# A change to a kernel

A Trainium2 kernel in Tile. Each change is traced through the code before it is run; then its result is given, and at the end why.

## The inputs

From the reference program:

~~~python
kernel_name = 'mk_macaron_d1_jaxref_r8_1a96ea'
~~~

The reference program's inputs, by name, type and shape:

~~~text
L0_attn_x: float32 [2, 1024, 128]
L0_attn_W_dkv: float32 [128, 32]
L0_attn_W_uk: float32 [32, 512]
L0_attn_W_uv: float32 [32, 512]
L0_attn_W_dq: float32 [128, 64]
L0_attn_W_uq: float32 [64, 512]
L0_attn_W_qr: float32 [64, 256]
L0_attn_W_kr: float32 [128, 32]
L0_attn_W_out: float32 [512, 128]
L0_attn_idx_wq: float32 [128, 256]
L0_attn_idx_wk: float32 [128, 64]
L0_attn_idx_w: float32 [4]
L0_attn_raw_delta: float32 [16]
L0_ffn_w_qkv: float32 [128, 384]
L0_ffn_w_o: float32 [128, 128]
L0_ffn_g1: float32 [128]
L0_ffn_b1: float32 [128]
L0_ffn_wg: float32 [128, 8]
L0_ffn_w1: float32 [8, 128, 512]
L0_ffn_bb1: float32 [8, 512]
L0_ffn_w2: float32 [8, 512, 128]
L0_ffn_bb2: float32 [8, 128]
L0_ffn_g2: float32 [128]
L0_ffn_b2: float32 [128]
~~~

## The kernel

This version passes the check below. Parts that the changes do not touch are left out, as marked.

~~~python
import math
from contextlib import ExitStack
import numpy as np
import concourse.bass as bass
import concourse.tile as tile
from concourse import mybir
from concourse.bass import ds, ts
from concourse.masks import make_identity
from concourse._compat import with_exitstack
F32 = mybir.dt.float32
BF16 = mybir.dt.bfloat16
I32 = mybir.dt.int32
U32 = mybir.dt.uint32
AF = mybir.ActivationFunctionType
ALU = mybir.AluOpType
AX = mybir.AxisListType
P = 128
B, L, D = 2, 1024, 128
NT = L // P
FH, FD = 16, 8
E, FF = 8, 512
NBLK = 15
NG = 4
H = 8
LW, NR = 64, 32
WIN = 79
SEG = P + WIN
ROW = 64
NEG = -1.0e30
SCALE_F = 1.0 / math.sqrt(FD)
SCALE_A = 96.0 ** -0.5
_C = {}
def _consts():
    cols = []
    def put(name, a):
        a = np.asarray(a, np.float64).reshape(P, -1).astype(np.float32)
        _C[name] = (sum(c.shape[1] for c in cols), a.shape[1])
        cols.append(a)
# ... lines 39 to 69 left out
    put("io8k", np.broadcast_to(np.tile(np.arange(8) * 128.0, 8), (P, 64)))
# ... lines 71 to 74 left out
    cand = s[None, :] <= p[:, None] - LW
    fut = s[None, :] > np.maximum(p, 63)[:, None]
    put("f0", np.where(cand, 0.0, np.where(fut, -3.0e38, -3.3e38)))
    return np.concatenate(cols, 1)
_CST = _consts()
NC, NSET, NFST = _CST.shape[1], _C["set"][1], _C["first"][1]
@with_exitstack
def kernel_body(ctx: ExitStack, tc: tile.TileContext, x, W_dkv, W_uk, W_uv, W_dq, W_uq, W_qr, W_kr,
                        W_out, idx_wq, idx_wk, idx_w, raw_delta, w_qkv, w_o, g1, b1, wg, w1, bb1, w2, bb2,
                        g2, b2, cst, out, dbg=None):
    nc = tc.nc
    V, S, G, T, SP = nc.vector, nc.scalar, nc.gpsimd, nc.tensor, nc.sync
    def bc(ap, shape, *dims):
        for d_ in dims:
            ap = ap.unsqueeze(d_)
        return ap.broadcast_to(shape)
    def after(inst, last):
        tc.add_manual_dep(inst.ins, last.ins.name,
                          mybir.DependencyInfo(mybir.DependencyClass.Sync, mybir.DependencyReason.DATA), reason="group")
    c1 = ctx.enter_context(tc.tile_pool(name="c1", bufs=1))
    pb = ctx.enter_context(tc.tile_pool(name="pb", bufs=2))
    fa = ctx.enter_context(tc.tile_pool(name="fa", bufs=2))
    dr = ctx.enter_context(tc.tile_pool(name="dr", bufs=2, space=bass.MemoryType.DRAM))
    d1 = ctx.enter_context(tc.tile_pool(name="d1", bufs=1, space=bass.MemoryType.DRAM))
    ps = ctx.enter_context(tc.tile_pool(name="ps", bufs=2, space=bass.MemoryType.PSUM))
    TAG = {}
    KTB, QTB, GTB = 1, 2, 5
    BUFS = {"s": 2, "w": 1, "e": 1, "av": 1, "d": 2, "i": 1}
    state, turns = {"mid": False}, {}
    def free(tag, alone):
        if state["mid"]:
            return tag
        turns[tag] = turns.get(tag, -1) + 1
        return alone[turns[tag] % len(alone)]
    FT = "d"
    WT, XT = "dw", "i"
    PT = "i"
    ET = "e"
    EXPLN = "natural_log_exp_and_others"
    def bank(tag, dt=F32, n=512):
        tag = TAG.get(tag, tag)
        return ps.tile([P, n], dt, tag=tag, name="ps_" + tag, bufs=BUFS[tag])
    GROUPS = [[(0, 2, 1), (2, 2, 1), (4, 2, 1), (6, 2, 1)], [(0, 4, 0), (4, 4, 0)], [(0, 4, 0), (4, 4, 0)],
              [(0, 4, 0), (4, 2, 1), (6, 2, 1)]]
    ALL = [(a, t0, nt, dn) for a in range(4) for t0, nt, dn in GROUPS[a]]
    X = [pb.tile([P, NT, D], F32, tag="X", name=f"X{b}") for b in range(B)]
    def load_x(b, t0, nt):
        SP.dma_start(X[b][:, t0:t0 + nt, :], x[b, P * t0:P * (t0 + nt)].rearrange("(i p) d -> p i d", p=P))
    load_x(0, 0, 2)
    wqkv = fa.tile([P, 2 * D], F32, tag="hh", name="wqkv", bufs=1)
    S.dma_start(wqkv, w_qkv[:, 0:2 * D])
    first = fa.tile([P, 512], F32, tag="hp", name="first", bufs=1)
    S.dma_start(first[:, 0:NFST], cst[:, 0:NFST])
    C = c1.tile([P, NC - NSET], F32, name="C")
    def cc(name):
        o, n = _C[name]
        return C[:, o - NSET:o - NSET + n]
    idf = c1.tile([P, P], F32, name="idf")
    make_identity(nc, idf)
    idb = c1.tile([P, P], BF16, name="idb")
    kst = c1.tile([P, FH // 2, L], BF16, name="kst")
    qz = [[c1.tile([P, 4 * 512], BF16, name=f"qz{j}{n}") for n in range(2)] for j in range(2)]
    def quad(j, k, nt):
        return qz[j][k // 2 % 2][:, 0:4 * P * nt].rearrange("p (u t) -> p u t", u=4)
    onesr = fa.tile([2, L], BF16, tag="oT", name="onesr", bufs=1)
    V.memset(onesr, 1.0)
    zt = fa.tile([P, D], F32, tag="xbT", name="zt")
    V.memset(zt, 0.0)
    G.memset(kst, 0.0)
    for n in range(2):
        for j in range(2):
            (V if n == j == 0 else G).memset(qz[j][n], 0.0)
    S.preload_act_table_set(EXPLN)
    wqk = c1.tile([P, 2, D], F32, name="wqk")
    for k in range(2):
        V.tensor_copy(wqk[:, k, :].rearrange("p (j d m) -> p j d m", j=2, d=FD),
                      wqkv[:, ts(k, D)].rearrange("p (m j d) -> p j d m", j=2, d=FD))
    V.tensor_copy(idb, idf)
    zb = zt.bitcast(BF16)
    qD, kD = {}, {}
    def parts(t0, nt):
        if (t0, nt) not in qD:
            qD[t0, nt] = q_ = d1.tile([7, 2, FD, FH // 2, P * nt], BF16, name=f"qD{t0}{nt}")
            kD[t0, nt] = d1.tile([2, 48, FH // 2, P * nt], BF16, name=f"kD{t0}{nt}")
            SP.dma_start(q_[6].rearrange("j d m (a t) -> (j d m) a t", t=256), bc(zb[:, 0:256], [P, nt // 2, 256], 1))
        return qD[t0, nt], kD[t0, nt]
    diagb = c1.tile([P, P], BF16, name="diagb")
    trib = c1.tile([P, P], BF16, name="trib")
    diagt = c1.tile([P, P], BF16, name="diagt")
    oneb = c1.tile([P, P], BF16, name="oneb")
    wv = c1.tile([P, D], F32, name="wv")
    wo = c1.tile([P, D], F32, name="wo")
    wgs = c1.tile([P, E], F32, name="wgs")
    g1b, b1b, g2b, b2b = (c1.tile([P, D], F32, name=n) for n in ("g1b", "b1b", "g2b", "b2b"))
    iwb = c1.tile([P, 4], F32, name="iwb")
    eb1 = c1.tile([P, 4 * E], F32, name="eb1")
    eb2 = c1.tile([E, D], F32, name="eb2")
    VP = FH * 9
    Vt = [c1.tile([P, NT * VP + 23], F32, name=f"Vt{b}") for b in range(B)]
    xs = [[d1.tile([NBLK * P, D], F32, name=f"xs{b}{g}") for g in range(2)] for b in range(B)]
    ysl = [[d1.tile([NBLK * P, D], F32, name=f"ysl{b}{g}") for g in range(2)] for b in range(B)]
    def prepare_stream():
        for j in range(2):
            SP.dma_start(kst[64 * j + 48:64 * j + 50, :, :], bc(onesr, [2, FH // 2, L], 1))
        load_x(0, 2, 2)
        yield 2.5
        SP.dma_start(wv, w_qkv[:, 2 * D:3 * D])
        V.tensor_copy(diagb, first[:, 0:P])
        V.tensor_copy(trib, first[:, P:2 * P])
        V.tensor_copy(diagt, first[:, 2 * P:3 * P])
        G.memset(Vt[0], 1.0)
        yield 5.0
        load_x(0, 4, 4)
        SP.dma_start(wo, w_o)
        SP.dma_start(wgs, wg)
        for t_, src in ((g1b, g1), (b1b, b1), (g2b, g2), (b2b, b2), (iwb, idx_w)):
            SP.dma_start(t_, src.partition_broadcast(P))
        SP.dma_start(C, cst[:, NSET:NC])
        yield 5.0
        V.memset(oneb, 1.0)
        V.tensor_scalar(g2b, g2b, 0.5, None, ALU.mult)
        V.tensor_scalar(b2b, b2b, 0.5, None, ALU.mult)
        SP.dma_start(eb2, bb2)
        ebt = fa.tile([4 * E, P], F32, tag="xbT", name="ebt")
        SP.dma_start(ebt, bb1.rearrange("e (c p) -> (e c) p", p=P))
        pt = bank("i")
        T.transpose(pt[:, 0:4 * E], ebt, idf[0:4 * E, 0:4 * E])
        V.tensor_copy(eb1, pt[:, 0:4 * E])
        yield 10.0
        G.memset(Vt[1], 1.0)
        load_x(1, 0, 8)
        for b in range(B):
            for g in range(2):
                yield 20.0
                SP.dma_start(xs[b][g].rearrange("(k p) d -> p k d", p=P), bc(zt, [P, NBLK, D], 1))
    mgb = c1.tile([P, 2 * SEG], BF16, name="mgb")
    m0b = c1.tile([P, 2 * SEG], BF16, name="m0b")
    WA = c1.tile([P, 288], F32, name="WA")
    WB = c1.tile([P, 288], F32, name="WB")
    iwq = c1.tile([P, 256], F32, name="iwq")
    iwk = c1.tile([P, 2, 64], F32, name="iwk")
    Wvo = c1.tile([P, 2, D], F32, name="Wvo")
    ebs = c1.tile([3 * E, FF + D], BF16, name="ebs")
    tabs = {}
    RM = c1.tile([64, NR // 2, 2, 16], F32, name="RM")
    for nm, n in (("q", NT), ("l", NT)):
        tabs[nm] = (c1.tile([P, n, 16], F32, name="ct" + nm), c1.tile([P, n, 16], F32, name="st" + nm))
    def setup(su):
        bbt = su.tile([E, FF + D], F32, name="bbt")
        SP.dma_start(bbt[:, 0:FF], bb1)
        SP.dma_start(bbt[:, FF:FF + D], bb2)
        bsp = su.tile([E, 3, FF + D], BF16, name="bsp")
# ... lines 227 to 231 left out
        Cs = su.tile([P, NSET - NFST], F32, name="Cs")
        SP.dma_start(Cs, cst[:, NFST:NSET])
        def cs(name):
            o, n = _C[name]
            return Cs[:, o - NFST:o - NFST + n]
# ... lines 237 to 243 left out
        dlt = su.tile([P, 17], F32, name="dlt")
# ... lines 245 to 248 left out
        dl = su.tile([P, 17], F32, name="dl")
# ... lines 250 to 252 left out
        cd = su.tile([P, 17], F32, name="cd")
        sd = su.tile([P, 17], F32, name="sd")
        pih = su.tile([P, 1], F32, name="pih")
        V.memset(pih, math.pi)
        S.activation(sd, dl, AF.Sin, scale=-2.0 * math.pi, bias=pih)
        after(S.preload_act_table_set(EXPLN), S.activation(cd, dl, AF.Sin, scale=-math.pi))
# ... lines 259 to 261 left out
        va = su.tile([64, NR // 2, 2], F32, name="va")
        vb = su.tile([64, NR // 2, 2], F32, name="vb")
# ... lines 264 to 267 left out
        for nm, n in (("q", NT), ("l", NT)):
# ... lines 269 to 271 left out
            tm = su.tile([P, n, 16], F32, name="tm" + nm)
            tn = su.tile([P, n, 16], F32, name="tn" + nm)
# ... lines 274 to 279 left out
        wdq = su.tile([P, 64], F32, name="wdq")
        SP.dma_start(wdq, W_dq)
        wuq = su.tile([64, 512], F32, name="wuq")
        SP.dma_start(wuq, W_uq)
        wqr = su.tile([64, 512], F32, name="wqr")
        SP.dma_start(wqr[:, 0:256], W_qr)
        wuk = su.tile([32, 512], F32, name="wuk")
        SP.dma_start(wuk, W_uk)
        wuv = su.tile([32, 512], F32, name="wuv")
        SP.dma_start(wuv, W_uv)
        wou = su.tile([64, H, D], F32, name="wou")
# ... lines 291 to 293 left out
        wdqT = su.tile([64, P], F32, name="wdqT")
        S.copy(wdqT, pt[0:64, 0:P])
        uqT = su.tile([64, H, 64], F32, name="uqT")
# ... lines 297 to 300 left out
        ukT = su.tile([64, H, 32], F32, name="ukT")
        uvT = su.tile([64, H, 32], F32, name="uvT")
# ... lines 303 to 308 left out
        pt = bank("d")
        for h in range(H):
            T.matmul(pt[0:64, ts(h, 32)], uqT[:, h, :], ukT[:, h, :], start=True, stop=True)
        S.copy(wqr[:, 256:512], pt[0:64, 0:256])
        pt = bank("d")
        T.matmul(pt, wdqT, wqr, start=True, stop=True)
        S.copy(WA[:, 0:256], pt[:, 0:256])
        S.copy(WB[:, 0:256], pt[:, 256:512])
        pt = bank("d")
        for h in range(H):
            T.matmul(pt[ts(h % 4, 32), ts(h // 4, P)], uvT[:, h, :], wou[:, h, :], start=True, stop=True)
        S.copy(Wvo.rearrange("p a d -> p (a d)"), pt[:, 0:256])
    def norm(pairs, key, pool=fa):
        n = len(pairs)
        bs = pool.tile([P, 4, 6], F32, tag="bs" + key, name="bs", bufs=1)
        mv = pool.tile([P, 4, 2], F32, tag="mv" + key, name="mv", bufs=1)
        for k, (_, src) in enumerate(pairs):
            V.bn_stats(bs[:, k, :], src)
            V.bn_aggr(mv[:, k, :], bs[:, k, :])
        vr = pool.tile([P, 4], F32, tag="vr" + key, name="vr", bufs=1)[:, 0:n]
        y = pool.tile([P, 4], F32, tag="rs" + key, name="rs", bufs=1)[:, 0:n]
        t_ = pool.tile([P, 4], F32, tag="rt" + key, name="rt", bufs=1)[:, 0:n]
        V.tensor_scalar(vr, mv[:, 0:n, 1], 1e-5, None, ALU.add)
        V.tensor_scalar(y.bitcast(I32), vr.bitcast(I32), -0.5, 1597463007.0, ALU.mult, ALU.add)
        for _ in range(3):
            V.tensor_tensor(t_, y, y, ALU.mult)
            V.tensor_tensor(t_, t_, vr, ALU.mult)
            V.tensor_scalar(t_, t_, -0.5, 1.5, ALU.mult, ALU.add)
            V.tensor_tensor(y, y, t_, ALU.mult)
        for k, (dst, src) in enumerate(pairs):
            V.tensor_scalar(dst, src, mv[:, k, 0:1], y[:, k:k + 1], ALU.subtract, ALU.mult)
    def turned(dst, src, tag, n=4):
        pt_ = bank(tag)
        for i in range(n):
            T.transpose(pt_[:, ts(i, P)], src(i), idf)
        S.copy(dst[:, 0:P * n], pt_[:, 0:P * n])
    events, clock, pace = {}, [0.0], {}
    def mark(*ev):
        events[ev] = clock[0]
    def interleave(gens):
        live = [[0.0, k, g, None] for k, g in enumerate(gens)]
        while live:
            s = min((s for s in live if s[3] is None or s[3] in events),
                    key=lambda s: (max(s[0], events.get(s[3], 0.0)), s[1]))
            s[0] = clock[0] = max(s[0], events.get(s[3], 0.0))
            try:
                y = next(s[2])
            except StopIteration:
                live.remove(s)
                continue
            s[3] = y if isinstance(y, tuple) else None
            if s[3] is None:
                s[0] += y * pace.get(s[1], 1.0)
    class Attend:
        def __init__(self, a):
            self.a, self.b = a, a % 2
            self.h = pb.tile([P, NT, D], F32, tag="h", name=f"h{a}")
            self.on = {}
        def project(self, t0, nt):
            b, h, n = self.b, self.h, P * nt
            norm([(h[:, i, :], X[b][:, i, :]) for i in range(t0, t0 + nt)], "p")
            hT = fa.tile([P, 512], F32, tag="hT", name="hT", bufs=1)
            turned(hT, lambda i: h[:, t0 + i, :], PT, nt)
            yield 2.0
            qd_, kd_ = parts(t0, nt)
            for which in (1, 0):
                pp = bank(PT)
                T.matmul(pp[:, 0:n], wqk[:, which, :], hT[:, 0:n], start=True, stop=True)
                sp = fa.tile([P, 3, 512], BF16, tag="sp", name="sp", bufs=1)[:, :, 0:n]
                rr = fa.tile([P, 512], F32, tag="rr", name="rr", bufs=1)[:, 0:n]
                S.copy(sp[:, 0, :], pp[:, 0:n])
                V.tensor_tensor(rr, pp[:, 0:n], sp[:, 0, :], ALU.subtract)
                V.tensor_copy(sp[:, 1, :], rr)
                V.tensor_tensor(sp[:, 2, :], rr, sp[:, 1, :], ALU.subtract)
                for r0, c in ((0, 3), (24, 2), (40, 1)):
                    if which == 0:
                        dst = qd_[r0 // 8:r0 // 8 + c].rearrange("c j d m t -> (j d m) c t")
                        SP.dma_start(dst, bc(sp[:, 3 - c, :], [P, c, n], 1))
                        continue
                    for j in range(2):
                        dst = kd_[j, r0:r0 + 8 * c].rearrange("(c d) m t -> (d m) c t", c=c)
                        SP.dma_start(dst, sp[64 * j:64 * j + 64, 0:c, :])
                yield 2.0
            pv = bank(PT)
            for i in range(nt):
                T.matmul(pv[:, ts(i, P)], hT[:, ts(i, P)], wv, start=True, stop=True)
            S.copy(Vt[b][:, t0 * VP:(t0 + nt) * VP].rearrange("p (i h c) -> p i h c", i=nt, c=9)[:, :, :, 0:FD],
                   pv[:, 0:n].rearrange("p (i h d) -> p i h d", i=nt, d=FD))
            yield 1.5
        def keys(self, t0, nt, m0):
            for j in range(2):
                SP.dma_start(kst[64 * j:64 * j + 48, m0:m0 + 4, P * t0:P * (t0 + nt)], kD[t0, nt][j, :, m0:m0 + 4, :])
        def maxima(self, t0, nt, n_, k_):
            j, m0 = n_ % 2, 4 * (n_ // 2)
            q = quad(j, k_, nt)
            SP.dma_start(q[64 * j:64 * j + 56], qD[t0, nt][:, j, :, m0:m0 + 4, :])
            mx = fa.tile([P, 2, 4, 4], F32, tag="mx", name="mx")[:, :, :, 0:nt]
            for il in range(nt):
                i = t0 + il
                for k0 in range(0, P * (i + 1), 512):
                    n = min(512, P * (i + 1) - k0)
                    per = 512 // n if n != 384 else 1
                    for u0 in range(0, 4, per):
                        pm = bank("s")
                        for u in range(per):
                            diag = k0 + n == P * (i + 1)
                            T.matmul(pm[:, u * n:u * n + n], q[:, u0 + u, ts(il, P)], kst[:, m0 + u0 + u, k0:k0 + n],
                                     start=True, stop=not diag)
                            if diag:
                                T.matmul(pm[:, u * n + n - P:u * n + n], idb, diagb, start=False, stop=True)
                        V.tensor_reduce(mx[:, k0 // 512, u0:u0 + per, il],
                                        pm[:, 0:per * n].rearrange("p (u n) -> p u n", n=n), AX.X, ALU.max)
                        yield COST["mx"]
            self.tail = (t0, nt, j, q, mx)
        def settle(self, t0, nt, j, q, mx):
            m1 = mx[:, 0]
            if t0 + nt > 4:
                V.tensor_tensor(m1, m1, mx[:, 1], ALU.max)
            mm = fa.tile([P, 2, 16], BF16, tag="mm", name="mm")[:, :, 0:4 * nt]
            ma, mb_ = (mm[:, a, :].rearrange("p (u i) -> p u i", u=4) for a in range(2))
            V.tensor_scalar(ma, m1, -1.0, None, ALU.mult)
            V.scalar_tensor_tensor(mb_, m1, -1.0, ma, ALU.mult, ALU.subtract)
            pt_ = bank("s", BF16, 1024)
            for a in range(2):
                T.transpose(pt_[0:4 * nt, ts(a, P)], mm[:, a, :], idb)
            ms = fa.tile([16, 2, P], BF16, tag="ms", name="ms")
            V.tensor_copy(ms[0:4 * nt].rearrange("h a t -> h (a t)"), pt_[0:4 * nt, 0:2 * P])
            for a in range(2):
                r = 64 * j + 48 + a
                SP.dma_start(q[r:r + 1].rearrange("p u (i t) -> p (u i) t", t=P), ms[0:4 * nt, a, :])
        def weigh(self, t0, nt, n_, k_, before):
            j_, m0, N = n_ % 2, 4 * (n_ // 2), P * nt
            q = quad(j_, k_, nt)
            if t0 not in self.on:
                self.on[t0] = fa.tile([P, 4, FH, FD], F32, tag="on", name="on", bufs=2)
            on = self.on[t0][:, 0:nt]
            av = bank("av")
            nk = t0 + nt
            def values(j, off, prs, last):
                for u in range(4):
                    hh = 2 * (m0 + u) + j_
                    m_ = T.matmul(av[32 * u:32 * u + 32, off:N], Vt[self.b][:, VP * j + 9 * hh:VP * j + 9 * hh + 32], prs[u],
                                  start=(j == 0), stop=(j == nk - 1))
                    if u == 0:
                        after(m_, last)
            pend, m = None, 0
            for j in range(nk):
                off = max(0, j - t0) * P
                n = N - off
                per = 512 // n if n != 384 else 1
                prs = []
                for u0 in range(0, 4, per):
                    st = bank(free("w", WT))
                    for u in range(per):
                        T.matmul(st[:, u * n:(u + 1) * n], kst[:, m0 + u0 + u, ts(j, P)], q[:, u0 + u, off:N],
                                 start=True, stop=(j < t0))
                        if j >= t0:
                            T.matmul(st[:, u * n:u * n + P], idb, diagt, start=False, stop=True)
                    pr = fa.tile([P, 512], F32, tag="pr", name="pr", bufs=PRB)
# ... lines 468 to 470 left out
                    m += 1
                    if m == LAG and before:
                        before()
                    if pend and u0 + per >= min(4, per * SKEW):
                        values(*pend)
                        pend = None
# ... lines 477 to 481 left out
            oT = fa.tile([P, 512], F32, tag="oT", name="oT", bufs=OTB)
            S.copy(oT[:, 0:N], av[:, 0:N])
            def rest():
                po = bank(free("w", WT))
                for il in range(nt):
                    T.transpose(po[:, ts(il, P)], oT[:, ts(il, P)], idf)
                pv = po[:, 0:N].rearrange("p (i h c) -> p i h c", h=4, c=32)
                rz = fa.tile([P, 4, 4, 1], F32, tag="rz", name="rz")[:, 0:nt]
                V.reciprocal(rz, pv[:, :, :, 8:9])
                h1 = 2 * m0 + j_
                V.tensor_tensor(on[:, :, h1:h1 + 7:2, :], pv[:, :, :, 0:8], rz.broadcast_to([P, nt, 4, FD]), ALU.mult)
            self.rest = rest
        def close(self, t0, nt):
            h4, on = self.h[:, t0:t0 + nt, :], self.on[t0]
            oTn = fa.tile([P, 512], F32, tag="oTn", name="oTn", bufs=1)
            turned(oTn, lambda il: on[:, il].rearrange("p h d -> p (h d)"), ET, nt)
            pw = bank(ET)
            for il in range(nt):
                T.matmul(pw[:, ts(il, P)], oTn[:, ts(il, P)], wo, start=True, stop=True)
            hp = fa.tile([P, 4, D], F32, tag="hp", name="hp", bufs=1)[:, 0:nt]
            V.tensor_tensor(hp, pw[:, 0:P * nt].rearrange("p (i d) -> p i d", d=D), h4, ALU.add)
            norm([(hp[:, il, :], hp[:, il, :]) for il in range(nt)], "c")
            V.tensor_tensor(hp, hp, bc(g1b, [P, nt, D], 1), ALU.mult)
            V.tensor_tensor(h4, hp, bc(b1b, [P, nt, D], 1), ALU.add)
    class Experts:
        def __init__(self, att, t0, nt):
            self.nt, self.h = nt, att.h[:, t0:t0 + nt, :]
            self.xs, self.ysl = xs[att.b][t0 // 4], ysl[att.b][t0 // 4]
        def gate(self):
            h, NG = self.h, self.nt
            self.hT = hT1 = fa.tile([P, 512], F32, tag="oTn", name="hT1", bufs=1)
# ... lines 513 to 516 left out
            lg = fa.tile([P, 4, E], F32, tag="lg", name="lg", bufs=1)[:, 0:NG]
            V.tensor_copy(lg.rearrange("p i e -> p (i e)"), pg[:, 0:NG * E])
            self.lt = lt = fa.tile([P, 4, 8], F32, tag="lt", name="lt", bufs=1)[:, 0:NG]
            ix = fa.tile([P, 4, 8], U32, tag="ix", name="ix", bufs=1)[:, 0:NG]
# ... lines 521 to 523 left out
            fx = fa.tile([P, 4, 2], F32, tag="fx", name="fx", bufs=1)[:, 0:NG]
            V.tensor_copy(fx, ix[:, :, 0:2])
            self.oh = oh = fa.tile([P, 2, 4, E], F32, tag="oh", name="oh", bufs=1)[:, :, 0:NG]
# ... lines 527 to 529 left out
            self.wt = wt = pb.tile([P, 4, 2], F32, tag="wt", name="wt")[:, 0:NG]
# ... lines 531 to 535 left out
        def route(self):
            h, oh = self.h, self.oh
            ab = fa.tile([P, NG + 1, E], BF16, tag="ab", name="ab", bufs=1)
            V.memset(ab[:, NG, :], 0.0)
            V.tensor_tensor(ab[:, 0:NG, :], oh[:, 0], oh[:, 1], ALU.add)
            NE = NG * E
# ... lines 542 to 546 left out
            cn = fa.tile([P, NE + E], F32, tag="cn", name="cn", bufs=1)
            V.tensor_copy(cn, pc[:, 0:NE + E])
            g8 = fa.tile([P, E, 8], F32, tag="g8", name="g8", bufs=1)
            nb = fa.tile([P, E], F32, tag="nb", name="nb", bufs=1)
            sb = fa.tile([P, E], F32, tag="sb", name="sb", bufs=1)
# ... lines 552 to 560 left out
            self.sl = sl = pb.tile([P, 2, NG], I32, tag="sl", name="sl")
            slf = fa.tile([P, 2, NG], F32, tag="slf", name="slf", bufs=1)
# ... lines 563 to 565 left out
            be = fa.tile([P, NBLK, E], F32, tag="be", name="be", bufs=1)
            self.bi = bi = pb.tile([P, NBLK], I32, tag="bi", name="bi")
            bf = fa.tile([P, NBLK], F32, tag="bf", name="bf", bufs=1)
# ... lines 569 to 572 left out
            self.be = bsel = pb.tile([3 * E, NBLK], BF16, tag="bsel", name="bsel")
# ... lines 574 to 578 left out
        def load1(self, kb):
            ev = SP.value_load(self.bi[0:1, kb:kb + 1], min_val=0, max_val=E - 1)
            xb = fa.tile([P, D], F32, tag="xb", name="xb", bufs=2)
            SP.dma_start(xb, self.xs[ts(kb, P), :])
            ew1 = fa.tile([P, FF], F32, tag="ew1", name="ew1", bufs=2)
            SP.dma_start(ew1, w1[ds(ev, 1)].rearrange("e p f -> p (e f)"))
            return kb, ev, xb, ew1
        def load2(self, ev):
            ew2 = fa.tile([P, 4, D], F32, tag="ew2", name="ew2", bufs=2)
            SP.dma_start(ew2, w2[ds(ev, 1)].rearrange("e (c p) d -> p (e c) d", p=P))
            return ew2
        def blocks(self, groups):
            order = [kb for grp in groups for kb in grp]
            nxt = self.load1(order[0])
            for grp in groups:
                hbs, evs = [], []
                for kb in grp:
                    _, ev, xb, ew1 = nxt
                    if kb + 1 < NBLK:
                        nxt = self.load1(kb + 1)
                    evs.append(ev)
                    pt_ = bank(free("e", XT))
                    T.transpose(pt_[:, 0:P], xb, idf)
                    xbT = fa.tile([P, P], F32, tag="xbT", name="xbT")
                    V.tensor_copy(xbT, pt_[:, 0:P])
                    ph = bank("e")
                    sel = self.be[:, kb:kb + 1].broadcast_to([3 * E, P])
                    for c in range(4):
                        T.matmul(ph[:, ts(c, P)], ew1[:, ts(c, P)], xbT, start=True, stop=False)
                        T.matmul(ph[:, ts(c, P)], ebs[:, ts(c, P)], sel, start=False, stop=True)
                    hb = fa.tile([P, FF], F32, tag="hb", name="hb", bufs=HBB)
                    last = S.copy(hb, ph)
                    hbs.append(hb)
                    yield COST["ex1"]
                ew2 = self.load2(evs[0])
                for hb in hbs:
                    a_ = S.activation(hb, hb, AF.Gelu_apprx_tanh)
                    after(a_, last)
                after(S.preload_act_table_set(EXPLN), a_)
                yield 2.0
                for n, (kb, hb) in enumerate(zip(grp, hbs)):
                    w2b = ew2
                    if n + 1 < len(hbs):
                        ew2 = self.load2(evs[n + 1])
                    py = bank("e")
                    for c in range(4):
                        T.matmul(py[:, 0:D], hb[:, ts(c, P)], w2b[:, c, :], start=(c == 0), stop=False)
                    T.matmul(py[:, 0:D], self.be[:, kb:kb + 1].broadcast_to([3 * E, P]), ebs[:, FF:FF + D],
                             start=False, stop=True)
                    yb = fa.tile([P, D], F32, tag="yb", name="yb")
                    V.tensor_copy(yb, py[:, 0:D])
                    SP.dma_start(self.ysl[ts(kb, P), :], yb)
                    yield COST["ex2"]
        def dense(self, late):
            h, nt, wt, oh, hT = self.h, self.nt, self.wt, self.oh, self.hT
            n = P * nt
            banks = ("e", "i") if late is None else late
            k_ = [0]
            def take():
                k_[0] += 1
                return bank(banks[k_[0] % len(banks)])
            gw = fa.tile([P, 2, E], F32, tag="gw", name="gw", bufs=1)[:, 0:nt]
            g2_ = fa.tile([P, 2, E], F32, tag="gv", name="gv", bufs=1)[:, 0:nt]
            V.tensor_tensor(gw, oh[:, 0], wt[:, :, 0:1].broadcast_to([P, nt, E]), ALU.mult)
            V.tensor_tensor(g2_, oh[:, 1], wt[:, :, 1:2].broadcast_to([P, nt, E]), ALU.mult)
            V.tensor_tensor(gw, gw, g2_, ALU.add)
            pw = take()
            for i in range(nt):
                T.transpose(pw[0:E, ts(i, P)], gw[:, i, :], idf)
            gT = fa.tile([E, 2 * P], F32, tag="rr", name="gT", bufs=1)
            V.tensor_copy(gT[:, 0:n], pw[0:E, 0:n])
            pw = take()
            for i in range(nt):
                T.matmul(pw[:, ts(i, P)], gT[:, ts(i, P)], eb2, start=True, stop=True)
            self.hh = hh = fa.tile([P, 2, D], F32, tag="hd", name="hd", bufs=1)[:, 0:nt]
            V.tensor_tensor(hh, pw[:, 0:n].rearrange("p (i d) -> p i d", d=D), h, ALU.add)
            md = mid[0].md if late else None
            def loads(e):
                if late:
                    ew = md.tile([P, 16, ROW], F32, tag="Gt", name="ew", bufs=GTB).rearrange("p a c -> p (a c)")
                    ew1, ew2 = ew[:, 0:FF], ew[:, FF:2 * FF].rearrange("p (c d) -> p c d", d=D)
                else:
                    ew1 = fa.tile([P, FF], F32, tag="ew1", name="ew1", bufs=2)
                    ew2 = fa.tile([P, 4, D], F32, tag="ew2", name="ew2", bufs=2)
                SP.dma_start(ew1, w1[e])
                SP.dma_start(ew2, w2[e].rearrange("(c p) d -> p c d", p=P))
                return ew1, ew2
            def hidden():
                if late:
                    hb = md.tile([P, 16, ROW], F32, tag="Gt", name="hid", bufs=GTB).rearrange("p a c -> p (a c)")
                    return hb[:, 0:2 * n], hb[:, 512:512 + 2 * n]
                return [fa.tile([P, FF], F32, tag="hb", name="hb", bufs=HBB)[:, 0:2 * n] for _ in range(2)]
            nxt = loads(0)
            for e in range(0, E, 2):
                ws, hbs = [], []
                for d_ in range(2):
                    ew1, ew2 = nxt
                    ws.append(ew2)
                    hb2 = hidden()
                    for c0 in (0, 2):
                        ph = take()
                        for c in range(2):
                            T.matmul(ph[:, ts(c, n)], ew1[:, ts(c0 + c, P)], hT[:, 0:n], start=True, stop=True)
                        k = 4 * (e + d_) + c0
                        last = V.tensor_tensor(hb2[c0 // 2].rearrange("p (c t) -> p c t", c=2),
                                               ph[:, 0:2 * n].rearrange("p (c t) -> p c t", c=2),
                                               bc(eb1[:, k:k + 2], [P, 2, n], 2), ALU.add)
                    hbs += hb2
                    if e + d_ + 1 < E:
                        nxt = loads(e + d_ + 1)
                    yield COST["dn1"]
                for hb in hbs:
                    a_ = S.activation(hb, hb, AF.Gelu_apprx_tanh)
                    after(a_, last)
                after(S.preload_act_table_set(EXPLN), a_)
                yield 1.0
                for d_ in range(2):
                    py = take()
                    for i in range(nt):
                        for c in range(4):
                            hb = hbs[2 * d_ + c // 2]
                            o = c % 2 * n + P * i
                            T.matmul(py[:, ts(i, P)], hb[:, o:o + P], ws[d_][:, c, :], start=(c == 0), stop=(c == 3))
                    for i in range(nt):
                        V.scalar_tensor_tensor(hh[:, i, :], py[:, ts(i, P)], gw[:, i, e + d_:e + d_ + 1], hh[:, i, :],
                                               ALU.mult, ALU.add)
                    yield COST["dn2"]
        def combine(self):
            h, wt, sl, NG = self.h, self.wt, self.sl, self.nt
            self.hh = hh = fa.tile([P, 4, D], F32, tag="hh", name="hh", bufs=1)
            for i in range(NG):
                yk = []
                for k in range(2):
                    y_ = fa.tile([P, D], F32, tag=f"yk{k}", name="yk", bufs=1)
                    G.indirect_dma_start(out=y_, out_offset=None, in_=self.ysl,
                                         in_offset=bass.IndirectOffsetOnAxis(ap=sl[:, k, i:i + 1], axis=0))
                    yk.append(y_)
                V.scalar_tensor_tensor(hh[:, i, :], yk[0], wt[:, i, 0:1], h[:, i, :], ALU.mult, ALU.add)
                V.scalar_tensor_tensor(hh[:, i, :], yk[1], wt[:, i, 1:2], hh[:, i, :], ALU.mult, ALU.add)
        def last(self):
            hh, NG = self.hh, self.nt
            norm([(hh[:, i, :], hh[:, i, :]) for i in range(NG)], "e")
            V.tensor_tensor(hh, hh, bc(g2b, [P, NG, D], 1), ALU.mult)
            V.tensor_tensor(hh, hh, bc(b2b, [P, NG, D], 1), ALU.add)
            return hh
    outv = out.rearrange("b (i p) d -> b p i d", p=P)
    atts = {}
    def project_stream(groups):
        for c, (a, t0, nt, _) in enumerate(groups):
            if c >= 2:
                yield ("B", c - 2 + AHEAD)
            if a >= 2:
                yield ("M", a - 2, t0 + nt - 1)
                yield ("X", a - 2, 7)
            if t0 == 0:
                atts[a] = Attend(a)
            yield from atts[a].project(t0, nt)
            mark("P", c)
    def scores_stream(groups):
        k, pend = 0, None
        def settle():
            nonlocal pend
            if pend:
                pend[0].settle(*pend[0].tail)
                mark("Q", pend[1])
                pend = None
        for c, (a, t0, nt, _) in enumerate(groups):
# ... lines 746 to 750 left out
            for n in range(4):
                if k >= 8 and t0 == 0 and n in (0, 2):
                    yield ("W", k - 3)
                if n == 0 or n == 2 and t0 == 0:
                    at.keys(t0, nt, 2 * n)
                if n == 0 and t0:
                    at.keys(t0, nt, 4)
                if k >= 4:
# ... lines 759 to 767 left out
    def weigh_stream(groups):
        k, pend = 0, None
        def settle():
            nonlocal pend
            if pend:
                pend[0]()
                mark("W", pend[1])
                pend = None
        for a, t0, nt, _ in groups:
            for n in range(4):
                if ("Q", k) not in events:
                    settle()
                yield ("Q", k)
                if n == 0 and k >= 8:
                    yield ("C", k // 4 - 2)
                yield 2.0
# ... lines 784 to 790 left out
    def gate_stream(groups):
        for c, (a, t0, nt, dn) in enumerate(groups):
# ... lines 793 to 801 left out
            if dn:
                mark("T", c)
                yield ("D", c)
            else:
                m_.route()
                yield COST["route"]
                mark("R", c)
    def put(c, a, t0, nt):
        b = a % 2
        hh = exps[c].last()
        xg = X[b][:, t0:t0 + nt, :]
        if a < 2:
            V.tensor_tensor(xg, hh, xg, ALU.add)
        else:
            V.tensor_tensor(hh, hh, xg, ALU.add)
            SP.dma_start(outv[b, :, t0:t0 + nt, :], hh)
        yield 4.0
        for i in range(t0, t0 + nt):
            mark("X", a, i)
    def expert_stream(groups):
        yield ("S",)
        for c, (a, t0, nt, dn) in enumerate(groups):
            if not dn:
                yield ("R", c)
                yield from exps[c].blocks(CUT)
                exps[c].combine()
                mark("K", c)
                yield COST["comb"]
                yield from put(c, a, t0, nt)
    def dense_stream(groups):
        for c, (a, t0, nt, dn) in enumerate(groups):
            if dn:
                yield ("T", c)
                yield from exps[c].dense(None if a < 2 else LATE[c == len(groups) - 1])
                mark("D", c)
                mark("K", c)
                yield from put(c, a, t0, nt)
    tab = [d1.tile([L, NR, ROW], F32, name=f"tab{b}") for b in range(B)]
    qd = [d1.tile([L, H, 96], F32, name=f"qd{b}") for b in range(B)]
    od = [d1.tile([L, H, 32], F32, name=f"od{b}") for b in range(B)]
    class Middle:
        def __init__(self, md):
            self.md = md
            self.kl = {}
            self.kiT = [md.tile([P, L], F32, name="kiT", bufs=1)] * B
            self.xT = {}
        def rotate(self, dst, src, ct, st, n):
            md = self.md
            ta = md.tile([P, 9, 2, 16], F32, tag="rta", name="rta", bufs=1)[:, 0:n]
            tb = md.tile([P, 9, 2, 16], F32, tag="rtb", name="rtb", bufs=1)[:, 0:n]
            V.tensor_tensor(ta, src, bc(ct, [P, n, 2, 16], 1, 1), ALU.mult)
            for j in range(2):
                V.tensor_tensor(tb[:, :, j, :], src[:, :, 1 - j, :], bc(st, [P, n, 16], 1), ALU.mult)
            V.tensor_tensor(dst[:, :, 0, :], ta[:, :, 0, :], tb[:, :, 0, :], ALU.subtract)
            V.tensor_tensor(dst[:, :, 1, :], ta[:, :, 1, :], tb[:, :, 1, :], ALU.add)
        def front(self, b, i):
            md, kiT = self.md, self.kiT[b]
            xn = md.tile([P, D], F32, tag="xn", name="xn", bufs=1)
            norm([(xn, X[b][:, i, :])], "m", md)
            xT = self.xT[b, i] = md.tile([P, P], F32, tag="xT", name="xT", bufs=2)
# ... lines 862 to 870 left out
            mu = md.tile([P, 288], F32, tag="mu", name="mu", bufs=1)
# ... lines 872 to 878 left out
            qr = md.tile([P, H, 96], F32, tag="qr", name="qr", bufs=1)
            kl = md.tile([P, 2, 64], F32, tag="kl", name="kl", bufs=1)
# ... lines 881 to 883 left out
            rs_ = md.tile([P, 9, 2, 16], F32, tag="rs_", name="rs_", bufs=1)
# ... lines 885 to 890 left out
            mu2 = md.tile([P, 2, 32], F32, tag="mu2", name="mu2", bufs=1)
# ... lines 892 to 896 left out
            muT = md.tile([64, P], F32, tag="muT", name="muT", bufs=1)
            V.tensor_copy(muT, pm_[0:64, 0:P])
            for a in range(2):
                tr = md.tile([P, 16, ROW], F32, tag="tr", name="tr", bufs=1)
# ... lines 901 to 909 left out
            KL = self.kl[b, i] = md.tile([P, 64 + P], F32, tag="KL", name="KL", bufs=KLB)
# ... lines 911 to 914 left out
        def index(self, b, i):
            md, kiT = self.md, self.kiT[b]
            W = 96 if i == 0 else P * i + 64
# ... lines 918 to 920 left out
            qi = md.tile([P, 2, P], F32, tag="qi", name="qi", bufs=1)
            S.copy(qi.rearrange("p k c -> p (k c)"), pi[:, 0:256])
            acc = md.tile([P, L], F32, tag="acc", name="acc", bufs=1)
            for hh in range(4):
                r = 64 * (hh % 2)
                for k0 in range(0, W, 512):
# ... lines 927 to 929 left out
                    R = md.tile([P, 512], F32, tag="R", name="R", bufs=1)
                    S.activation(R[:, 0:n], pi[:, 0:n], AF.Relu)
                    if hh == 0:
                        V.tensor_scalar(acc[:, k0:k0 + n], R[:, 0:n], iwb[:, 0:1], None, ALU.mult)
                    else:
                        V.scalar_tensor_tensor(acc[:, k0:k0 + n], R[:, 0:n], iwb[:, hh:hh + 1], acc[:, k0:k0 + n],
                                               ALU.mult, ALU.add)
                    yield 1.0
            if i == 0:
                V.tensor_tensor(acc[:, 0:W], acc[:, 0:W], cc("f0"), ALU.add)
            else:
                v_ = acc[:, W - P:W]
                V.tensor_tensor(v_, v_, cc("past"), ALU.add)
            iu = md.tile([P, NR], U32, tag="iu", name="iu")
            for r in range(4):
                v8 = md.tile([P, 8], F32, tag="v8", name="v8")
# ... lines 946 to 950 left out
            fi = md.tile([P, NR], F32, tag="fi", name="fi")
            V.scalar_tensor_tensor(fi, iu, float(NR), cc("io32"), ALU.mult, ALU.add)
            f4 = md.tile([P, 4, NR], F32, tag="f4", name="f4", bufs=1)
# ... lines 954 to 956 left out
            ia = md.tile([P, 32], I32, tag="ia", name="ia", bufs=4)
# ... lines 958 to 960 left out
        def gather(self, b, i):
            md, ia = self.md, self.ias[b, i]
            Gh = [md.tile([P, 16, ROW], F32, tag="Gt", name="Gt", bufs=GTB) for _ in range(2)]
            tabf = tab[b][0:P * (i + 1)].rearrange("l r c -> (l r) c")
            for k in range(32):
                G.indirect_dma_start(out=Gh[k // 16][:, k % 16, :], out_offset=None, in_=tabf,
                                     in_offset=bass.IndirectOffsetOnAxis(ap=ia[:, k:k + 1], axis=0))
            return Gh
        def queries(self, b, i):
            md = self.md
            ql = md.tile([P, NT, 64], F32, tag="ql", name="ql", bufs=1)
            src = qd[b][ts(i, P)].rearrange("(k t) h c -> (t h) k c", k=8)
            qs = md.tile([P, NT, 64], F32, tag="qs", name="qs", bufs=1)
            SP.dma_start(qs, src[:, :, 0:64])
            SP.dma_start(ql, src[:, :, 32:96])
            vl = md.tile([WIN, 8, 32], F32, tag="vl", name="vl")
            tv = tab[b][0:1, 0, 32:64]
            RS = NR * ROW
            if i == 0:
                SP.dma_start(vl[:, 0:4, :], bass.AP(tv.tensor, tv.offset, [[RS, WIN], [0, 4], [1, 32]]))
                SP.dma_start(vl[:, 4:8, :], bass.AP(tv.tensor, tv.offset + RS, [[RS, WIN], [16 * RS, 4], [1, 32]]))
            else:
                SP.dma_start(vl, bass.AP(tv.tensor, tv.offset + (P * i - 63) * RS,
                                         [[RS, WIN], [16 * RS, 8], [1, 32]]))
            return qs, ql, vl
        def turn(self, qs, ql):
            md = self.md
            qsT = md.tile([P, 8, 64], F32, tag="qsT", name="qsT", bufs=QTB)
# ... lines 989 to 993 left out
            for o in range(2):
                for e in range(2):
                    copy = S.copy if e else V.tensor_copy
                    copy(q3[64 * o:64 * o + 64, :, e], p3[64 * e:64 * e + 64, :, :, o])
            qlT = md.tile([P, 4, P], F32, tag="qlT", name="qlT", bufs=QTB)
            turned(qlT.rearrange("p k c -> p (k c)"), lambda k: ql[:, 2 * k:2 * k + 2, :].rearrange("p k c -> p (k c)"), "d")
            return qsT, qlT
        def keysT(self, Gh, kp):
            pk = bank("d")
            for k in range(4):
                g0 = 4 * (4 * (kp // 2) + kp % 2 + 2 * (k // 2)) + 2 * (k % 2)
                T.transpose(pk[:, ts(k, P)], Gh[g0 // 16][:, g0 % 16:g0 % 16 + 2, :].rearrange("p g c -> p (g c)"), idf)
            KT = self.md.tile([P, 4, P], F32, tag="KT", name="KT", bufs=KTB)
            S.copy(KT.rearrange("p k c -> p (k c)"), pk)
            return KT
        def scores(self, b, i, kp, KT, qsT, qlT, zs):
            md, KL = self.md, self.kl[b, i]
            sc = bank("d")
            m_ = m0b if (i == 0 and kp < 2) else mgb
            T.matmul(sc[:, 0:2 * SEG], idb, m_, start=True, stop=False)
            for u in range(2):
                k = 4 * (kp // 2) + kp % 2 + 2 * u
                ws = max(16 * k + 1, 0 if i else 64)
                for g_ in range(4):
                    r, o = 64 * (g_ % 2), 32 * g_
# ... lines 1019 to 1023 left out
            mx2 = md.tile([P, 2], F32, tag="mx2", name="mx2")
# ... lines 1025 to 1027 left out
            pe = md.tile([P, 2, SEG], F32, tag="pe", name="pe", bufs=2)
# ... lines 1029 to 1032 left out
        def values(self, kp, Gh, vl, pe, os_):
# ... lines 1034 to 1038 left out
            pT = md.tile([P, 2, P], F32, tag="pT", name="pT", bufs=1)
            V.tensor_copy(pT.rearrange("p u c -> p (u c)"), pp[:, 0:256])
            pL = md.tile([WIN, 2, P], F32, tag="pL", name="pL", bufs=1)
# ... lines 1042 to 1051 left out
        def part(self, b, i, os_, zs):
            V.reciprocal(zs, zs)
            V.tensor_tensor(os_, os_, bc(zs, [P, 8, 32], 2), ALU.mult)
            SP.dma_start(od[b][ts(i, P)].rearrange("(k t) h c -> (t h) k c", k=8), os_)
        def finish(self, b, i):
            md, Xb = self.md, X[b]
            oi = md.tile([P, H * 32], F32, tag="oi", name="oi", bufs=1)
# ... lines 1059 to 1062 left out
            onT = md.tile([P, 2, P], F32, tag="onT", name="onT", bufs=1)
# ... lines 1064 to 1070 left out
    def setup_stream():
        yield 20.0
        with tc.tile_pool(name="su", bufs=1) as su:
            setup(su)
        mid.append(Middle(ctx.enter_context(tc.tile_pool(name="md", bufs=2, reuse_waits="tile"))))
        mark("S")
# ... lines 1077 to 1091 left out
    def index_stream(batches):
        k = 0
        for b in batches:
            for i in range(NT):
                yield ("F", b, i)
                if k >= 3:
                    yield ("G", batches[(k - 3) // 8], (k - 3) % 8)
                yield from mid[0].index(b, i)
                mark("I", b, i)
                k += 1
    def attend_stream(batches):
# ... lines 1103 to 1127 left out
        def close():
            q = done.pop(0)
            m_.finish(q["b"], q["i"])
            mark("M", q["b"], q["i"])
        def flush():
            while turned_ or scored:
                yield from step()
            while done:
                yield 2.0
                close()
        for b in batches:
            for i in range(NT):
                if ("I", b, i) not in events or i == 4:
                    yield from flush()
                yield ("I", b, i)
# ... lines 1143 to 1147 left out
                q["o"] = m_.md.tile([P, 8, 32], F32, tag="os_", name="os_", bufs=2)
                q["z"] = m_.md.tile([P, 8], F32, tag="zs", name="zs", bufs=2)
                yield 2.0
                for kp in range(4):
                    yield from step((q, kp))
                    if kp == 3 and done:
                        close()
        yield from flush()
        state["mid"] = False
    PRB, HBB = 4, 5
    AHEAD = 1
    LATE = [("i", "e"), ("s", "w", "i", "e")]
    CUT = [range(k, k + 5) for k in range(0, NBLK, 5)]
    KLB = 4
    LAG, SKEW, OTB = 2, 2, 1
    PACE = {1: 1.0, 2: 1.0, 3: 1.0, 4: 1.0, 5: 1.0, 6: 1.0, 7: 1.0, 8: 1.0, 9: 1.0, 10: 1.0}
    COST = {"mx": 0.8, "wg": 0.8, "close": 9.0, "gate": 5.0, "route": 12.0, "comb": 8.0, "ex1": 3.5, "ex2": 2.0, "dn1": 3.0, "dn2": 2.5, "kp": 4.0, "kq": 3.0}
    ab = [q for q in ALL if q[0] < 2 or not dbg]
    streams = [setup_stream(), scores_stream(ab), weigh_stream(ab), expert_stream(ab)]
    if dbg != "ffn":
# ... lines 1168 to 1180 left out
_INS = ['L0_attn_x', 'L0_attn_W_dkv', 'L0_attn_W_uk', 'L0_attn_W_uv', 'L0_attn_W_dq', 'L0_attn_W_uq', 'L0_attn_W_qr',
# ... lines 1182 to 1184 left out
_OUTS = [((2, 1024, 128), 'float32')]
def kernel(**inputs):
# ... lines 1187 to 1193 left out
    for name in _INS:
        a = _np.ascontiguousarray(inputs[name])
        arrays[f"in_{name}_dram"] = a
        args.append(nc.dram_tensor(f"in_{name}_dram", a.shape, _mybir.dt.from_np(a.dtype), kind="ExternalInput").ap())
    arrays["in_cst_dram"] = _CST
    args.append(nc.dram_tensor("in_cst_dram", _CST.shape, _mybir.dt.from_np(_CST.dtype), kind="ExternalInput").ap())
    for i, (shape, dtype) in enumerate(_OUTS):
        dt = _mybir.dt.from_np(_np.dtype(dtype))
        args.append(nc.dram_tensor(f"out_{i}_dram", shape, dt, kind="ExternalOutput").ap())
# ... lines 1203 to 1208 left out
~~~

## The check

Each version is built for the chip and then run in the instruction-level simulator with its race detector on. The run must end, and the outputs must be finite and agree with the reference within bounds. A version can fail by a data race, a semaphore race, a deadlock, NaN or inf, wrong values, a read of memory that it has not written, or a refusal by the build. The simulator fills memory that was never written with NaN and refuses most reads of bytes that still belong to an earlier tile. Tile gives a tile its slot at its first write; tiles of one tag take their slots in the order in which the code first writes them, while other ready work may be reordered; a deadlock over slots is found when the kernel is built. The race detector takes semaphore waits and drains, with what follows from them, as order. Queue order serves between TensorE's matmuls and transposes, except in the row-tile case below; on another engine it does not order a compute instruction's write after an earlier compute instruction's read, whatever the distance. It also counts as data races, when nothing orders them, two engines on one PSUM bank and 32-partition quadrant, reads included; two matmuls from different row tiles of one tiling mode into one bank and quadrant; and two Pool instructions in which different Q7 cores both read or both write the same 16 partitions, the cores being counted from each operand's start partition. A wait on an engine's compute instruction covers its earlier compute instructions. Most reads of SBUF or PSUM bytes last written under another tensor's name are refused, padding included.

## Change 1, to the kernel above

~~~diff
--- before.py
+++ after.py
@@ -140,7 +140,8 @@
     V.memset(onesr, 1.0)
     zt = fa.tile([P, D], F32, tag="xbT", name="zt")
     V.memset(zt, 0.0)
-    G.memset(kst, 0.0)
+    for m in range(8):
+        G.memset(kst[:, m, :], 0.0)
     for n in range(2):
         for j in range(2):
             (V if n == j == 0 else G).memset(qz[j][n], 0.0)
@@ -374,8 +375,11 @@
             for which in (1, 0):
                 pp = bank(PT)
                 T.matmul(pp[:, 0:n], wqk[:, which, :], hT[:, 0:n], start=True, stop=True)
-                sp = fa.tile([P, 3, 512], BF16, tag="sp", name="sp", bufs=1)[:, :, 0:n]
-                rr = fa.tile([P, 512], F32, tag="rr", name="rr", bufs=1)[:, 0:n]
+                if which or nt > 2:
+                    sp_ = fa.tile([P, 3, 512], BF16, tag="sp", name="sp", bufs=1)
+                    rr_ = fa.tile([P, 512], F32, tag="rr", name="rr", bufs=1)
+                o = 0 if which or nt > 2 else n
+                sp, rr = sp_[:, :, o:o + n], rr_[:, o:o + n]
                 S.copy(sp[:, 0, :], pp[:, 0:n])
                 V.tensor_tensor(rr, pp[:, 0:n], sp[:, 0, :], ALU.subtract)
                 V.tensor_copy(sp[:, 1, :], rr)
@@ -387,7 +391,7 @@
                         continue
                     for j in range(2):
                         dst = kd_[j, r0:r0 + 8 * c].rearrange("(c d) m t -> (d m) c t", c=c)
-                        SP.dma_start(dst, sp[64 * j:64 * j + 64, 0:c, :])
+                        (G if self.a == t0 == 0 and j else SP).dma_start(dst, sp[64 * j:64 * j + 64, 0:c, :])
                 yield 2.0
             pv = bank(PT)
             for i in range(nt):
~~~

### Trace

1. The diff, hunk by hunk.
 - The one `G.memset(kst, 0.0)` becomes eight, on `kst[:, m, :]`, each [128, 1024] bf16.
 - In `project`, `sp_`/`rr_` (tags "sp", "rr", bufs=1) are made once for both `which` values when nt <= 2, with halves at column `o`.
 - The j=1 store of `sp` into `kd_` goes to `G` when a and t0 are 0.

2. Memsets: m=0 covers elements 0..1023 of a partition row, m=4 covers 4096..5119, m=7 covers 7168..8191. The union is the old 8192. Is a byte first read without its zero? `maxima` reads `kst[:, m0 + u0 + u, k0:k0 + n]` over all 128 partitions. Rows 50..63 of each half come from the memset of that m, and the other rows from `keys` or `onesr`. All writes carry the name `kst`, so each matmul gets its dependency.

3. Do the eight Pool writes clash across Q7 cores? All start at partition 0, so core k keeps partitions 16k..16k+15, and the slices are disjoint. The `onesr` DMAs span all m and take edges to all eight memsets. Zero memsets on bf16 SBUF are legal on Pool.

4. Column arithmetic. With nt=2, n=256: which=1 gives o=0, columns 0..255; which=0 gives o=256, columns 256..511. With nt=4, n=512: both passes create fresh tiles and o=0. The order is `(1, 0)`, so `sp_` and `rr_` exist before the reusing pass.

5. Contents for which=0: `S.copy(sp[:, 0, :], pp)` writes, V reads plane 0, and V writes planes 1 and 2, all in columns 256..511. The DMA for (0,3) reads plane 0, (24,2) plane 1, (40,1) plane 2, over the same columns. The still running key DMAs read columns 0..255. No byte is read unwritten or overwritten under a DMA.

6. Pool DMA: trips a=0, t0=0, j=1, three stores. The source is `sp[64:128, 0:c, :]` and the destination `kd_[1, ...]`, bf16 on both sides, so no cast. SBUF partitions come from dim 0. The DMA page of the Trainium skill says a DMA issued from GpSimd is SWDGE, and that a shared queue does not order a dependent DMA. `keys` later reads `kD` from SP; that is a tracked tile access and receives a completion wait. For a=0 the `qD`/`kD` key (0,2) has no other user, since later groups at t0=0 have nt=4.

7. Slot lifetime. For nt=2, `rr_` now lives across `yield 2.0`. Does another stream use the tag? `dense` has `gT = fa.tile([E, 2 * P], F32, tag="rr", name="gT", bufs=1)`. If its first write is traced between the two passes, gT waits for `rr_`, whose last access is in pass which=0.

8. Would that be a cycle? For a<2 `banks` is ("e", "i"), and the first `take()` picks index 1, "i", bufs 1. The transposes fill it and `V.tensor_copy(gT[:, 0:n], pw...)` empties it. Pass which=0 needs `pp = bank(PT)`, also "i", written later in code. So pw waits for gT, gT for `rr_`, `rr_` for pp, pp for pw. That interleaving would deadlock in the build.

9. Does it occur? Project groups with nt=2 are c=0..3 of the first phase and two of a=3. Projects 0 and 1 run at the start, and project 2 waits for ("B", 1). Dense 0 follows the fourth weighed quad, a close of 9.0 and a gate of 5.0. Project 3 waits for ("B", 2), and its exposed window is one 2.0 interval. Projects 4 to 8 use nt=4, with fresh tiles each pass.

10. Rough times: quads of chunk 0 cost 3*0.8=2.4 in `maxima`, quads of chunk 1 cost 8*0.8=6.4. B,2 therefore falls in the same region as dense 0's start. The marks of "B", "W" and the close sit in partly omitted `scores_stream`, `weigh` and `gate_stream`, so the order cannot be fixed to within 2 units. The suspicion remains possible, not shown.

11. In a=3, project (6,2) waits for the score stage of the preceding chunk, while that chunk's dense stage comes after its weighing, closing and gate. These lie well apart. Tag "sp" has no other printed user; its DMAs are tracked readers before the next group.

12. Forecast: the data paths, regions and Pool DMA close. The riskiest new access is the second-half write of `rr_` after the yield, against gT on the one "rr" slot. No printed line makes dense 0 start inside the window; ("B", c - 2 + AHEAD) and ("T", c) govern it. A pass is more likely, with a build-time slot deadlock as the leading alternative.

Verdict before the run: it passes the check (chance of passing: 70 in 100).

### Result

The version deadlocked.

~~~text
DeadlockException: Deadlock detected!
Tile ab_11089 (needed by I-11090, InstMemset from kernel.py::543) is waiting for a slot of tag 'ab' (without tag= or offset=, a tile's tag is its name) of pool 'fa' (bufs=1); all of that tag's slots are held by ab_7982.
Tile ew1_1292 (needed by I-1294, InstDMACopy from kernel.py::667) is waiting for a slot of tag 'ew1' (without tag= or offset=, a tile's tag is its name) of pool 'fa' (bufs=2); all of that tag's slots are held by ew1_1201, ew1_1215.
Tile ew2_1293 (needed by I-1295, InstDMACopy from kernel.py::668) is waiting for a slot of tag 'ew2' (without tag= or offset=, a tile's tag is its name) of pool 'fa' (bufs=2); all of that tag's slots are held by ew2_1202, ew2_1216.
Tile ps_i_1207 (needed by I-1208, InstMatmult from kernel.py::685) is waiting for a slot of tag 'i' of pool 'ps' (bufs=1); all of that tag's slots are held by ps_i_1191.
Tile gT_1194 (needed by I-1195, InstTensorCopy from kernel.py::653) is waiting for a slot of tag 'rr' of pool 'fa' (bufs=1); all of that tag's slots are held by rr_1153.
If the tiles on a line above must be live at the same time, raise bufs= for their tag or give some of them another tag.
  line 1207, in kernel: with _tile.TileContext(nc, schedule_with_timeline_sim=True) as tc:
~~~

## Trying a fix

Step 8 found this cycle: `gT_1194` waits for `rr_1153`, `ps_i_1191` holds "i" until `gT` is written, and the late pass's `pp` needs "i". Step 9 wrongly discounted it. `rr_` feeds no DMA, so a fresh tile per pass cures it, costing no SBUF; `sp_` may stay shared.

~~~diff
--- before.py
+++ after.py
@@ -378,7 +378,7 @@
                 if which or nt > 2:
                     sp_ = fa.tile([P, 3, 512], BF16, tag="sp", name="sp", bufs=1)
-                    rr_ = fa.tile([P, 512], F32, tag="rr", name="rr", bufs=1)
                 o = 0 if which or nt > 2 else n
-                sp, rr = sp_[:, :, o:o + n], rr_[:, o:o + n]
+                sp = sp_[:, :, o:o + n]
+                rr = fa.tile([P, 512], F32, tag="rr", name="rr", bufs=1)[:, 0:n]
                 S.copy(sp[:, 0, :], pp[:, 0:n])
                 V.tensor_tensor(rr, pp[:, 0:n], sp[:, 0, :], ALU.subtract)
~~~

Each `rr` now ends within its own pass, before the yield, so `gT` can take the slot without waiting for a later `pp`. `sp_` still lives across the yield, but no other printed tile uses its tag. No space is added. The eight memsets and the three Pool stores have not yet run in the simulator, because the build stopped first; a race or a further slot wait there is the remaining risk, judged small. Chance of passing: 88 in 100.

The patched version passed the check.

The run confirms that a fresh `rr` per pass removes the slot cycle; the patched version was not run on a chip. It also passed the memsets and Pool stores together, proving neither alone. The patch cures the fault and gives up the shared halves of `rr_`, keeping those of `sp_`. Another tag for `gT` would be another place to mend. The message does not name `pp`: the waiter `ps_i_1207`, at line 685, is the first `ph` of `dense` itself. It queues on "i" behind `ps_i_1191`, and the `pp` of the late pass needs the same slot. "Step 9 wrongly discounted it" is false: steps 10 and 12 did.

## Why change 1 failed

The rule comes from the slot rules of the check and the message: tiles of one tag are first written, and so take their slots, in code order, and a slot frees only after its tile's last access. Before the change each trip of `for which in (1, 0)` made its own `rr`, whose accesses all preceded the yield, so `dense` could be traced in the gap without waiting on work still to come.

On a chip. The build stops while the instructions are being ordered, so no program exists and nothing reaches a chip.

The trace in hindsight. Steps 7 and 8 built the right cycle. Step 10 is where it was let go: "The suspicion remains possible, not shown", and step 12 turned that into a pass because "No printed line makes dense 0 start inside the window". The opposite needed showing: a printed line that keeps `dense` out of it. For a < 2 `project_stream` yields only ("B", c - 2 + AHEAD), from c = 2 on, before a group, `dense_stream` waits for ("T", c), and the yield inside `project` is a plain 2.0 that names no event. With four nt=2 groups for a=0 and dense work on the same groups, the printed lines show no guard against the overlap.

Step 9's "project 2 waits for ("B", 1)" is right, by c - 2 + AHEAD with c=2, AHEAD=1. Its "two of a=3" is also right. Step 11 ruled a=3 apart without a count, which is unproven. Step 6's Pool stores raised no complaint in the patched version.

To carry over. When a change stretches a tile across a generator's yield, list every other user of its tag. If one can find all the tag's slots taken while it holds something that the stretched tile's last use needs, look for an event that keeps the streams apart. Without one, whether the build deadlocks turns on the order in which the streams are traced.
